# A change to a kernel

A Trainium2 kernel in Tile. Each change is traced through the code before it is run; then its result is given, and at the end why.

## The inputs

The reference program's inputs, by name, type and shape:

~~~text
L0_attn_x: float32 [4, 512, 128]
L0_attn_wq: float32 [128, 128]
L0_attn_wk: float32 [128, 128]
L0_attn_wv: float32 [128, 128]
L0_attn_wgq: float32 [128, 64]
L0_attn_wgk: float32 [128, 64]
L0_attn_wgv: float32 [128, 64]
L0_attn_r_out_w: float32 [64, 128]
L0_attn_gate_local_w: float32 [16, 8]
L0_attn_gate_remote_w: float32 [16, 8]
L0_attn_w_out: float32 [128, 128]
L0_ffn_w_gate: float32 [352, 128]
L0_ffn_w_up: float32 [352, 128]
L0_ffn_w_down: float32 [128, 352]
L1_attn_w_q: float32 [128, 1024]
L1_attn_w_k: float32 [128, 1024]
L1_attn_w_v: float32 [128, 1024]
L1_attn_w_u: float32 [1024, 128]
L1_attn_b_u: float32 [128]
L1_ffn_w1_w: float32 [512, 128]
L1_ffn_w1_s: float32 [512]
L1_ffn_w2_w: float32 [512, 128]
L1_ffn_w2_s: float32 [512]
L1_ffn_h1_w: float32 [512, 512]
L1_ffn_h1_s: float32 [512]
L1_ffn_h2_w: float32 [512, 512]
L1_ffn_h2_s: float32 [512]
L1_ffn_w3_w: float32 [128, 512]
L1_ffn_w3_s: float32 [128]
L2_attn_Wqkv: float32 [128, 384]
L2_attn_Wproj: float32 [128, 128]
L2_attn_lambda_q1: float32 [64]
L2_attn_lambda_k1: float32 [64]
L2_attn_lambda_q2: float32 [64]
L2_attn_lambda_k2: float32 [64]
L2_ffn_Wqkv: float32 [6, 128, 3072]
L2_ffn_q_scale: float32 [6, 64]
L2_ffn_k_scale: float32 [6, 64]
L2_ffn_Wo: float32 [6, 1024, 128]
L2_ffn_ln_g: float32 [6, 128]
L2_ffn_ln_b: float32 [6, 128]
L2_ffn_W1: float32 [6, 128, 682]
L2_ffn_b1: float32 [6, 682]
L2_ffn_W2: float32 [6, 341, 128]
L2_ffn_b2: float32 [6, 128]
L3_attn_A: float32 [128, 16, 16]
L3_attn_Bp: float32 [128, 16]
L3_attn_Cp: float32 [128, 16]
L3_attn_Dp: float32 [128]
L3_attn_Wg: float32 [128, 128]
L3_attn_bg: float32 [128]
L3_attn_gamma: float32 [128]
L3_attn_beta: float32 [128]
L3_ffn_wqkv: float32 [2, 128, 1536]
L3_ffn_q_scale: float32 [2, 64]
L3_ffn_k_scale: float32 [2, 64]
L3_ffn_wo: float32 [2, 512, 128]
L3_ffn_ln_g: float32 [2, 128]
L3_ffn_ln_b: float32 [2, 128]
L3_ffn_w1: float32 [2, 128, 682]
L3_ffn_b1: float32 [2, 682]
L3_ffn_w2: float32 [2, 341, 128]
L3_ffn_b2: float32 [2, 128]
~~~

## The kernel

This version passes the check below. Parts that the changes do not touch are left out, as marked.

~~~python
import math
from contextlib import ExitStack
import numpy as np
import concourse.bass as bass
import concourse.tile as tile
from concourse import mybir
F32 = mybir.dt.float32
BF16 = mybir.dt.bfloat16
AF = mybir.ActivationFunctionType
ALU = mybir.AluOpType
AX = mybir.AxisListType
PSUM = bass.MemoryType.PSUM
DRAM = bass.MemoryType.DRAM
B, S, D = 4, 512, 128
NTOK = B * S
NT = S // 128
# ... lines 17 to 25 left out
class Net:
    def __init__(self, tc, ctx, a, out):
        self.tc, self.nc, self.a, self.out = tc, tc.nc, a, out
        self.ctx, nc = ctx, self.nc
        self.pool = lambda name, bufs=1, **kw: tc.tile_pool(name=name, bufs=bufs, **kw)
        enter = ctx.enter_context
        self.keep = enter(self.pool("keep"))
        self.small = enter(self.pool("small", 4))
        core = self.keep.tile([128, 896], F32, name="core")
        nc.scalar.dma_start(core, a["k_core"])
        self.ident = core[:, 0:128]
        self.mean = core[:, 128:256]
        self.flip = core[:, 256:384]
# ... lines 39 to 44 stand in the diff
        stack = ExitStack()
        pool = stack.enter_context(self.pool("stream"))
        self.xT = pool.tile([128, NTOK], F32, name="xT")
        self.sT = pool.tile([128, NTOK], F32, name="sT")
        for b in range(B):
            self.nc.sync.dma_start(self.tok(self.xT, b), self.tok(src, b))
            if s is not None:
                self.nc.scalar.dma_start(self.tok(self.sT, b), self.tok(s, b))
        return stack
    def scratch(self):
        stack = ExitStack()
        self.tmp = stack.enter_context(self.pool("tmp", 2))
        self.psS, self.psT, self.psM = (stack.enter_context(self.pool(n, 2, space=PSUM)) for n in ("psS", "psT", "psM"))
        return stack
    def shifted(self, yb, pool, bufs):
        nc = self.nc
        hb = pool.tile([128, S], F32, name="hb", tag="hb", bufs=bufs)
        nc.gpsimd.memset(hb[64:128, 0:1], 0.0)
        nc.vector.tensor_copy(hb[0:64, :], yb[0:64, :])
# ... lines 64 to 68 left out
    def load(self, pool, src, shape=None, name=None, tag="", queue=None):
        t = pool.tile(list(shape or src.shape), F32, name=name, tag=tag or name)
        (queue or self.nc.sync).dma_start(t, src)
        return t
    def copy(self, out, in_):
        self.turn ^= 1
        if self.turn:
            self.nc.vector.tensor_copy(out, in_)
        else:
            self.nc.scalar.copy(out, in_)
    def S2(self):
        return self.psS.tile([128, 2, 512], F32, name="S", tag="S")
    def T(self):
        return self.psT.tile([128, 4, 128], F32, name="T", tag="T")
    def M(self):
        return self.psM.tile([128, 512], F32, name="M", tag="M")
    def mm(self, out, lhsT, rhs, start=True, stop=True):
        self.nc.tensor.matmul(out, lhsT, rhs, start=start, stop=stop)
    def transpose(self, out, in_):
        n = in_.shape[0]
        self.nc.tensor.transpose(out, in_, self.ident[:n, :n])
    def layernorm(self, dst, src, gamma=None, beta=None):
        nc = self.nc
        m = self.M()
# ... lines 93 to 108 left out
        bc = self.M()
        for q in range(NT):
            self.mm(bc[:, q * 128 : (q + 1) * 128], self.row[:, q, :], rows)
        if gamma is None:
            nc.vector.tensor_tensor(dst, xc, bc, ALU.mult)
        else:
            nc.vector.scalar_tensor_tensor(xc, xc, gamma, bc, ALU.mult, ALU.mult)
            nc.gpsimd.tensor_scalar(dst, xc, beta, None, ALU.add)
    def norm_x(self):
        for b in range(B):
            self.layernorm(self.tok(self.xn, b), self.tok(self.xT, b))
    def combine(self, b, f, scale=1.0, last=False):
# ... lines 121 to 123 left out
        nc.vector.tensor_tensor(g, g, self.tok(self.sT, b), ALU.mult)
        x = self.tok(self.xT, b)
        nc.gpsimd.tensor_tensor(x, x, g, ALU.add)
        if last:
            nc.sync.dma_start(self.out[:, b * S : (b + 1) * S], x)
    def masked_max(self, out, scores, mask, mx):
        self.nc.vector.tensor_tensor_reduce(
            out=out, in0=scores, in1=mask, scale=1.0, scalar=LOWEST,
            op0=ALU.add, op1=ALU.max, accum_out=mx,
# ... lines 133 to 135 left out
    def local_latent_attention(self):
        nc, a, tok = self.nc, self.a, self.tok
        scale = 1.0 / math.sqrt(8.0)
        with self.pool("l0c") as C, self.pool("l0w", 2) as W:
            wq = self.load(C, a["L0_attn_wq"], name="l0_wq")
            wk = self.load(C, a["L0_attn_wk"], name="l0_wk")
            wv = self.load(C, a["L0_attn_wv"], name="l0_wv")
            wgq = self.load(C, a["L0_attn_wgq"], name="l0_wgq")
# ... lines 144 to 146 left out
            rout = self.load(C, a["L0_attn_r_out_w"], name="l0_rout")
            wout = self.load(C, a["L0_attn_w_out"], name="l0_wout")
            gcol = self.load(C, a["l0_gates"], name="l0_gcol")
# ... lines 150 to 164 left out
            for b in range(B):
                xb = tok(self.xn, b)
                QT = W.tile([128, S], F32, name="l0_QT")
# ... lines 168 to 170 left out
                KT = W.tile([128, S], F32, name="l0_KT")
# ... lines 172 to 178 left out
                V = W.tile([128, NT, 128], F32, name="l0_V")
# ... lines 180 to 218 left out
                for q in range(NT):
# ... lines 220 to 291 left out
                    self.copy(PT, t)
                    o = self.M()
# ... lines 294 to 298 left out
                    nc.vector.tensor_tensor(
                        rem, o[:, 0:64].rearrange("p (h d) -> p h d", d=8),
                        r.unsqueeze(2).to_broadcast([128, 8, 8]), ALU.mult,
# ... lines 302 to 305 left out
                    self.copy(remT, t[0:64, 0, :])
                    o = self.M()
                    self.mm(o[:, 0:128], remT, rout)
                    rg = W.tile([128, 16, 8], F32, name="l0_rg")
                    nc.vector.tensor_tensor(
                        rg, o[:, 0:128].rearrange("p (h d) -> p h d", d=8),
                        gates[:, 16:32].unsqueeze(2).to_broadcast([128, 16, 8]), ALU.mult,
                    )
                    nc.gpsimd.tensor_tensor(mix, mix, rg, ALU.add)
                    t = self.T()
                    self.transpose(t[:, 0, :], mix.rearrange("p h d -> p (h d)"))
                    self.copy(CT[:, qs], t[:, 0, :])
                p = self.M()
                self.mm(p, wout, CT)
                self.copy(tok(self.sT, b), p)
    def fp4(self, pool, q, x, n):
# ... lines 322 to 325 left out
        nc.vector.tensor_scalar(sc, amax, 1.0 / 6.0, 1e-12, ALU.mult, ALU.max)
# ... lines 327 to 329 left out
        nc.vector.tensor_tensor(xs, x, inv.unsqueeze(2).to_broadcast([128, n, 16]), ALU.mult)
# ... lines 331 to 335 left out
        nc.vector.tensor_scalar(acc, mag, 5.0, 2.0, ALU.is_gt, ALU.mult)
        for mid in (3.5, 2.5):
            nc.vector.scalar_tensor_tensor(acc, mag, mid, acc, ALU.is_gt, ALU.add)
        nc.vector.tensor_scalar(low, mag, 1.75, None, ALU.is_gt)
        nc.vector.scalar_tensor_tensor(acc, acc, 2.0, low, ALU.mult, ALU.add)
        for mid in (1.25, 0.75, 0.25):
            nc.vector.scalar_tensor_tensor(acc, mag, mid, acc, ALU.is_gt, ALU.add)
        nc.vector.scalar_tensor_tensor(acc, acc, 0.5, sgn, ALU.mult, ALU.mult)
        nc.gpsimd.tensor_tensor(q, acc, sc.unsqueeze(2).to_broadcast([128, n, 16]), ALU.mult)
    def fp4_swiglu(self):
        nc, a = self.nc, self.a
        with self.pool("f0c") as C, self.pool("f0q", 2) as Q, self.pool("f0w", 2) as W:
            wgu = C.tile([128, 6, 128], F32, name="f0_wgu")
            nc.gpsimd.memset(wgu[96:128, :, :], 0.0)
            for i, w in enumerate((a["L0_ffn_w_gate"], a["L0_ffn_w_up"])):
                nc.sync.dma_start(wgu[:, 3 * i : 3 * i + 2, :], w[0:256].rearrange("(t p) k -> p t k", p=128))
                nc.sync.dma_start(wgu[0:96, 3 * i + 2, :], w[256:352])
            wd = self.load(C, a["L0_ffn_w_down"], name="f0_wd")
# ... lines 354 to 356 left out
            for i in range(2):
                t = self.T().rearrange("p a b -> p (a b)")
                for j, rows in enumerate((128, 128, 96)):
                    self.transpose(t[:, 128 * j : 128 * j + rows], wq[0:rows, 3 * i + j, :])
                self.copy(wguT[:, i, :], t[:, 0:352])
# ... lines 362 to 366 left out
            for j, (k0, rows) in enumerate(ktiles):
                self.transpose(t[0:rows, j, :], dq[:, k0 : k0 + rows])
                self.copy(wdT[0:rows, j, :], t[0:rows, j, :])
            for b in range(B):
                xt = W.tile([128, NT, 128], F32, name="f0_xt")
                t = self.T()
                for q in range(NT):
# ... lines 374 to 379 stand in the diff
                for q in range(NT):
                    self.transpose(t[:, q, :], xq[:, q, :])
                self.copy(xqT, t)
                h = W.tile([128, NT, 352], F32, name="f0_h")
                for q in range(NT):
                    p = self.S2()
                    for i in range(2):
                        self.mm(p[:, i, 0:352], xqT[:, q, :], wguT[:, i, :])
                    sg = W.tile([128, 352], F32, name="f0_sg")
# ... lines 389 to 395 stand in the diff
                    for q in range(NT):
                        self.transpose(t[0:rows, q, :], hq[:, q, k0 : k0 + rows])
                    self.copy(hT[0:rows, j, :], t[0:rows].rearrange("p a b -> p (a b)"))
                p = self.M()
# ... lines 400 to 405 stand in the diff
        tiles = (((0, 3, 0),), ((1, 3, 0),), ((0, 2, 0), (0, 0, 384)), ((1, 2, 0), (1, 0, 384)), ((0, 1, 0), (1, 1, 256)))
        with self.pool("l1c") as C, self.pool("l1w", 2) as W, self.pool("l1p", 4) as PP, \
                self.pool("l1ps", 3, space=PSUM) as PS, self.pool("l1po", 2, space=PSUM) as PO:
            S2 = lambda: PS.tile([128, 2, 512], F32, name="S", tag="S")
            w = C.tile([128, 3072], F32, name="l1_w")
            for i, n in enumerate(("w_q", "w_k", "w_v")):
                nc.sync.dma_start(w[:, 1024 * i : 1024 * (i + 1)], a["L1_attn_" + n])
            wu = self.load(C, a["L1_attn_w_u"].rearrange("(t p) n -> p t n", p=128), name="l1_wu")
            bu = self.load(C, a["l1_bu"], name="l1_bu")
            cmask = self.load(C, a["k_causal"], name="l1_cmask", queue=nc.scalar)
            def values(b):
                V = W.tile([128, NT, 1024], F32, name="l1_V")
                for t in range(NT):
# ... lines 419 to 423 left out
                    self.copy(V[:, t, :], p.rearrange("p a b -> p (a b)"))
                return V
            def project(b, hp):
# ... lines 427 to 429 left out
                QT = PP.tile([128, S], F32, name="l1_QT")
                nc.scalar.mul(QT, p[:, 0, :], -scale)
                KT = PP.tile([128, S], F32, name="l1_KT")
                self.copy(KT, p[:, 1, :])
                return QT, KT
            def softmax(QK, tile_):
                s = S2()
                for u, q, c in tile_:
                    n = 128 * (q + 1)
                    for e in range(2):
                        rows = slice(64 * e, 64 * e + 64)
                        self.mm(s[:, e, c : c + n], QK[u][0][rows, q * 128 : n], QK[u][1][rows, :n])
                P = PP.tile([128, 2, S], F32, name="l1_P")
                k = len(tile_)
                mn = self.stat(4, "l1_mn")
                rs = self.stat(4, "l1_rs")
                for j, (u, q, c) in enumerate(tile_):
                    n = 128 * (q + 1)
                    for e in range(2):
                        i = k * e + j
                        nc.vector.tensor_tensor_reduce(
                            out=P[:, e, c : c + n], in0=s[:, e, c : c + n], in1=cmask[:, S - n :], scale=1.0,
                            scalar=-LOWEST, op0=ALU.add, op1=ALU.min, accum_out=mn[:, i : i + 1],
# ... lines 453 to 460 left out
                if tile_[0][1] == 2:
                    for j, (u, q, c) in enumerate(tile_):
                        n = 128 * (q + 1)
                        Pj = P[:, :, c : c + n]
                        nc.gpsimd.tensor_tensor(Pj, Pj, rv[:, :, j : j + 1].to_broadcast([128, 2, n]), ALU.mult)
                else:
                    Pj = P.rearrange("p e (j n) -> p (e j) n", j=k)
                    nc.gpsimd.tensor_tensor(
                        Pj, Pj, r[:, 0 : 2 * k].unsqueeze(2).to_broadcast([128, 2 * k, S // k]), ALU.mult
                    )
                return P
            def turn(P, PT, tile_):
# ... lines 473 to 477 left out
                for u, q, c in tile_:
                    self.copy(PT[u][:, :, 0 : q + 1, 128 * q : 128 * q + 128], tv[:, :, c // 128 : c // 128 + q + 1, :])
            def weigh(PT, V, OT, hp):
                o = PO.tile([128, S], F32, name="o", tag="o")
                for k in range(NT):
                    for e in range(2):
                        h = 2 * hp + e
                        nc.tensor.matmul(
                            o[64 * e : 64 * e + 64, 128 * k :], V[:, k, 64 * h : 64 * h + 64], PT[:, e, k, 128 * k :],
                            start=k == 0, stop=True, skip_group_check=k > 0,
                        )
                self.copy(OT[:, hp, :], o)
# ... lines 490 to 494 left out
            units = [(b, g, i) for b in range(B) for g in range(4) for i in range(5)]
# ... lines 496 to 501 left out
            for i in range(len(units) + 2):
# ... lines 503 to 507 left out
                if i >= 2:
                    b, g, t = units[i - 2]
                    if t == 0:
                        PT = [PP.tile([128, 2, NT, S], F32, name="l1_PT", bufs=3) for _ in range(2)]
# ... lines 512 to 517 left out
    def ternary_ffn(self):
        nc, a = self.nc, self.a
        with self.pool("f1c") as C, self.pool("f1w", 2) as W:
            w1 = self.load(C, a["l1_w1T"], name="f1_w1")
            w2 = self.load(C, a["l1_w2T"], name="f1_w2")
            h1 = self.load(C, a["l1_h1T"].rearrange("(t p) o -> p t o", p=128), name="f1_h1")
            h2 = self.load(C, a["l1_h2T"].rearrange("(t p) o -> p t o", p=128), name="f1_h2")
            w3 = self.load(C, a["l1_w3T"].rearrange("(t p) o -> p t o", p=128), name="f1_w3")
            sc = self.load(C, a["l1_scales"], name="f1_sc")
            for b in range(B):
                xb = self.tok(self.xn, b)
                h = W.tile([128, 4, S], F32, name="f1_ha")
                for t in range(4):
# ... lines 531 to 535 left out
                    nc.vector.scalar_tensor_tensor(h[:, t, :], p[:, 1, :], sc[:, 4 + t : 5 + t], z, ALU.mult, ALU.mult)
                for i, w in enumerate((h1, h2)):
                    g = W.tile([128, 4, S], F32, name=f"f1_h{i}")
                    for t in range(4):
                        p = self.M()
# ... lines 541 to 545 left out
                p = self.M()
# ... lines 547 to 549 left out
    def diff_attention(self):
        with ExitStack() as stack:
            pool = lambda name, bufs=1, **kw: stack.enter_context(self.pool(name, bufs, **kw))
# ... lines 553 to 556 left out
            for i in range(5):
# ... lines 558 to 562 left out
                merge(run)
            d.project()
    def transformer(self, pre, depth, heads, window, consts):
        with ExitStack() as stack:
            pool = lambda name, bufs=1, **kw: stack.enter_context(self.pool(pre + name, bufs, **kw))
# ... lines 568 to 570 left out
            t.exp_tables()
            rows = [(l, b) for l in range(depth) for b in range(B)]
            for i in range(len(rows) + 2):
                run = []
                for n, make in enumerate((t.queries_keys, t.attention, t.feed_forward)):
# ... lines 576 to 678 stand in the diff
                p = self.M()
                self.mm(p, wg, xb)
                xg = W.tile([128, 16, 32], F32, name="l3_xg")
                nc.scalar.activation(xg.rearrange("p c u -> p (c u)"), p, AF.Sigmoid, bias=cols[:, 1:2])
                back = W.tile([128, 16, 32], F32, name="l3_back")
                nc.vector.tensor_tensor(back[:, :, ::-1], xg, xb.rearrange("p (c u) -> p c u", u=32), ALU.mult)
# ... lines 685 to 727 stand in the diff
                self.copy(ys[:, 16 * i : 16 * i + 16, :], y[i])
            for b in range(B):
                yb = W.tile([128, S], F32, name="l3_y")
                nc.vector.transpose(yb, ys[:, :, 16 * b : 16 * b + 16].rearrange("p r c -> p c r"))
                self.layernorm(self.tok(self.sT, b), yb, cols[:, 2:3], cols[:, 3:4])
    def run(self):
        with self.stream(self.a["xT"]):
# ... lines 735 to 742 stand in the diff
                self.ternary_ffn()
                self.norm_x()
            self.diff_attention()
            dram = self.ctx.enter_context(self.pool("dram", space=DRAM))
            away = [dram.tile([128, NTOK], F32, name=n) for n in ("away_x", "away_s")]
# ... lines 748 to 750 left out
        with self.stream(*away):
            with self.scratch():
                for b in range(B):
# ... lines 754 to 756 left out
            self.transformer("l3", consts="k_l3", **L3F)
            with self.scratch():
                for b in range(B):
                    self.combine(b, self.tok(self.xn, b), last=True)
def merge(run):
    run, totals = [g for g, _ in run], [t for _, t in run]
    done = [0.0] * len(run)
    while run:
        i = min(range(len(run)), key=lambda k: done[k])
        try:
            done[i] += next(run[i]) / totals[i]
        except StopIteration:
            del run[i], done[i], totals[i]
class _DiffAttention:
    BANKS = (((0, 0, 0),), ((1, 0, 0),), ((0, 1, 0), (0, 3, 384)), ((1, 1, 0), (1, 3, 384)), ((0, 2, 0), (1, 2, 256)))
    def __init__(self, net, C, W, PP, PS, PO, DR):
        self.net, self.nc, self.W, self.PP, self.PS, self.PO, self.DR = net, net.nc, W, PP, PS, PO, DR
        nc, a = net.nc, net.a
        dense = net.load(C, a["L2_attn_Wqkv"], name="l2_dense")
# ... lines 776 to 778 left out
        self.wp = net.load(C, a["L2_attn_Wproj"], name="l2_wp")
        k = net.load(C, a["k_diff"], name="l2_k", queue=nc.scalar)
# ... lines 781 to 784 left out
        nc.vector.tensor_copy(self.identb, net.ident)
        lv = C.tile([128, 4, 64], F32, name="l2_lv")
        for i, n in enumerate(("q1", "k1", "q2", "k2")):
            nc.scalar.dma_start(
                lv[:, i, :], a["L2_attn_lambda_" + n].rearrange("(o n) -> o n", o=1).to_broadcast([128, 64])
            )
        prod = C.tile([128, 2, 64], F32, name="l2_prod")
        for i in range(2):
            nc.vector.tensor_tensor(prod[:, i, :], lv[:, 2 * i, :], lv[:, 2 * i + 1, :], ALU.mult)
        lsum = C.tile([128, 2], F32, name="l2_lsum")
        nc.vector.tensor_reduce(lsum, prod, axis=AX.X, op=ALU.add)
# ... lines 796 to 799 left out
        nc.vector.tensor_scalar(self.neg_lam, self.neg_lam, -LAMBDA_INIT, None, ALU.add)
        self.att = C.tile([128, B, NT, 128], F32, name="l2_att")
# ... lines 802 to 804 left out
    def mask(self, out):
        self.nc.tensor.matmul(out, self.identb, self.later, start=False, stop=True, skip_group_check=True)
    def maxima(self, quarter):
        net, nc, W = self.net, self.nc, self.W
        xn = net.xn.rearrange("p (b s) -> p b s", b=B)
        s0 = 128 * quarter
        QT = W.tile([128, 128, 32], F32, name="l2_QT")
        KT = W.tile([128, 128, 8], F32, name="l2_KT")
        VT = W.tile([128, 128, 8], F32, name="l2_VT")
        for j0 in (32, 40, 0, 8, 16, 24):
            p = self.S2()
            for j in range(8):
                for b in range(B):
# ... lines 818 to 821 left out
            dst, j1 = (QT, j0) if j0 < 32 else (KT if j0 < 40 else VT, 0)
            dst = dst[:, :, j1 : j1 + 8].rearrange("p s j -> p j s")
            p = p.rearrange("p a (j s) -> p (a j) s", s=128)
            if j0 < 32:
                net.copy(dst, p)
            else:
                nc.scalar.activation(dst, p, AF.Identity, bias=self.ones)
            yield 1
        QT = QT.rearrange("p s j -> p (s j)")
        KT = KT.rearrange("p s j -> p (s j)")
        VT = VT.rearrange("p s j -> p (s j)")
        V = W.tile([128, 8, 128], F32, name="l2_V")
# ... lines 834 to 877 left out
    def outputs(self, quarter):
        net, nc = self.net, self.nc
        QT, KT, V = self.made.pop(quarter)
# ... lines 881 to 956 left out
class _Transformer:
    def __init__(self, net, pre, heads, window, pools, consts):
        self.net, self.nc, self.a, self.pre = net, net.nc, net.a, pre
        self.heads, self.W, self.inner = heads, window, heads * 64
# ... lines 961 to 963 left out
        self.PS, self.PM, C, self.TB, self.WT, self.QK, self.VP, self.PP, self.TP = pools
        nc, a = self.nc, self.a
        self.T = 4 if self.split else 2
        self.NU = self.T * 64 // window
        self.cols = net.load(C, a[pre + "cols"], name=pre + "_cols")
# ... lines 969 to 988 left out
    def M(self):
        return self.PM.tile([128, 512], F32, name="M", tag="M")
# ... lines 991 to 1018 left out
    def ff_weights(self, l):
        if ("ff", l) not in self.weights:
            nc, a, pre, WT = self.nc, self.a, self.pre, self.WT
# ... lines 1022 to 1032 left out
        net, nc, W = self.net, self.nc, self.W
# ... lines 1034 to 1102 left out
        W, odd = self.W, S // 2
# ... lines 1104 to 1106 left out
    def scores(self, qk, gp, tp, j):
        net, nc, W, T = self.net, self.nc, self.W, self.T
# ... lines 1109 to 1112 left out
        for t in range(T):
            for g in range(2):
                for h in range(2):
                    for bl in range(self.NB):
                        for e in range(2):
# ... lines 1118 to 1122 left out
                            net.nc.tensor.matmul(
# ... lines 1124 to 1126 left out
                                tile_position=(r.start, W * bl),
# ... lines 1128 to 1130 left out
        flat = s.rearrange("p e (n k) -> p (e n) k", k=2 * W)
        mx = net.stat(n, "mx")
        nc.vector.tensor_reduce(mx, flat, axis=AX.X, op=ALU.max)
# ... lines 1134 to 1147 left out
    def weighted(self, P, r, vo, ve, tp, j, OT):
        net, nc, W, T = self.net, self.nc, self.W, self.T
# ... lines 1150 to 1183 left out
        else:
            nc.vector.tensor_tensor(
                On.rearrange("p n e d -> p (n e) d"), o.rearrange("p (n d) -> p n d", d=64),
                r.unsqueeze(2).to_broadcast([128, 4 * T, 64]), ALU.mult,
            )
        t = (self.S2() if self.split else self.M().unsqueeze(1)).rearrange("p a (b q) -> p (a b) q", q=128)
# ... lines 1190 to 1193 left out
        for g in range(2):
            nc.scalar.copy(ov[:, j, g], tv[:, g])
        yield 0.9 if self.split else 0.45
    def attention(self, l, b):
# ... lines 1198 to 1203 left out
        for i in range(len(units) + 1):
            if i < len(units):
                gp, tp, j = units[i]
                P = yield from self.scores(qk, gp, tp, j)
                if j == 0:
                    ve = self.ve[gp if self.split else tp]
                    vo = yield from self.values(self.part("v", l, gp), hb, tp, ve)
                    OT = self.TP.tile([128, 4, 128 * self.T], F32, name=self.pre + "_OT", bufs=1)
                ready[i] = (*P, vo, ve, tp, j, OT)
            if i:
                yield from self.weighted(*ready[i - 1])
                gp, tp, j = units[i - 1]
                if j == 1:
                    o = ready[i - 1][-1]
                    wo = self.part("o", l, gp)
                    p = self.M()[:, 0 : 128 * self.T]
                    for t in range(4):
                        net.mm(p, wo[:, t, :], o[:, t, :], t == 0, t == 3)
                        yield 0.86 if self.split else 0.43
                    ys = yb[:, 128 * self.T * tp : 128 * self.T * (tp + 1)]
                    nc.vector.tensor_tensor(ys, ys, p, ALU.add)
    def feed_forward(self, l, b):
# ... lines 1226 to 1231 left out
        sq = self.TP.tile([128, S], F32, name="ffg", bufs=1)
        nc.scalar.activation(sq, p[:, 0, :], AF.Square)
        yield 0.86
        net.mm(p[:, 1, :], net.mean, sq)
        rstd = self.TP.tile([128, S], F32, name="ffu", bufs=3)
        nc.scalar.activation(rstd, p[:, 1, :], AF.Ln, bias=net.eps)
        nc.scalar.activation(rstd, rstd, AF.Exp, scale=-0.5)
        nc.vector.tensor_tensor(hb, p[:, 0, :], rstd, ALU.mult)
        nc.vector.tensor_scalar(hb, hb, self.col(l, 0), self.col(l, 1), ALU.mult, ALU.add)
        yield 0.86
        u = []
        for j, (k0, rows) in enumerate(HID_TILES):
# ... lines 1244 to 1246 left out
            g = self.TP.tile([128, S], F32, name="ffg", bufs=1)
            nc.scalar.activation(g[0:rows], p[0:rows, 1, :], AF.Gelu, bias=self.col(l, 5 + j)[0:rows])
            u.append(self.TP.tile([128, S], F32, name="ffu", bufs=3))
            nc.vector.scalar_tensor_tensor(
                u[j][0:rows], p[0:rows, 0, :], self.col(l, 2 + j)[0:rows], g[0:rows], ALU.add, ALU.mult
            )
        self.exp_tables()
        yield 5.2
        p = self.M()
        for j, (k0, rows) in enumerate(HID_TILES):
            net.mm(p, w2[0:rows, j, :], u[j][0:rows], j == 0, j == 2)
        nc.vector.scalar_tensor_tensor(yb, p, self.col(l, 8), yb, ALU.add, ALU.add)
        yield 2.6
def _constants():
    f = np.float32
    p = np.arange(128)[:, None]
# ... lines 1263 to 1266 left out
    c["k_core"] = np.concatenate(
        [np.eye(128), np.full((128, 128), 1.0 / 128), np.eye(128)[::-1], rows.reshape(128, 512)], 1
    )
    j = np.arange(160)[None]
    band = np.where((j > p) & (j <= p + 32), 0.0, NEG)
    n = np.arange(64)[None]
    lmask = [np.where(n <= (q * 128 + p) // 8, 0.0, NEG) for q in range(NT)]
    hm = (p // 8 == np.arange(16)[None]).astype(f)
    hl = (p % 64 // 8 == np.arange(8)[None]).astype(f)
    c["k_l0"] = np.concatenate([band, *lmask, hm, hl], 1)
# ... lines 1277 to 1285 stand in the diff
        spread = np.zeros((128, 128), f)
        for r in range(4):
            sel[32 * r : 32 * r + 32, r] = 1.0
            spread[r::32, 32 * r : 32 * r + 32] = 1.0
        cen = np.eye(128) - 1.0 / 128
        block, i = np.arange(128) // w, np.arange(128)[:, None] % w
        j = np.arange(w)[None]
        mask = np.zeros((128, NT, 2, 2, w), f)
        for q in range(NT):
            for blk in range(128 // w):
                rows = block == blk
                own, before = (0, 1) if blk % 2 == 0 else (1, 0)
                mask[rows, q, :, own] = np.where(j <= i, 0.0, MASKED)[rows][:, None]
                seen = (j >= i) & (q + blk > 0)
                mask[rows, q, :, before] = np.where(seen, 0.0, MASKED)[rows][:, None]
        c["k_" + name] = np.concatenate([sel, spread, cen, mask.reshape(128, -1)], 1)
        c["k_rot_" + name] = _rotary(w // 2, w)
    return {k: np.ascontiguousarray(v, dtype=f) for k, v in c.items()}
def _rotary(per_power, window):
    f = np.float32
    half = np.arange(0, 64, 2, dtype=f)
    inv_freq = (f(1.0) / f(10000.0) ** (half / f(64))).astype(f)
    t = np.arange(S, dtype=f)
    freqs = (t[:, None] * inv_freq[None]).astype(f)
    base = ((half + f(0.4 * 64)) / f(1.4 * 64)).astype(f)
    power = ((t - f(S // 2)) / f(per_power)).astype(f)
    scale = base[None].astype(np.float64) ** power[:, None].astype(np.float64)
    cos, sin = np.cos(freqs.astype(np.float64)), np.sin(freqs.astype(np.float64))
    order = t.astype(int).reshape(-1, 2, window).transpose(1, 0, 2).reshape(-1)
    q = [cos * scale, cos * scale, sin * scale, -sin * scale]
    k = [x[order] for x in (cos / scale, cos / scale, sin / scale, -sin / scale)]
    tabs = np.stack(q + k).transpose(2, 0, 1).astype(f)
    return np.concatenate([tabs] * 4, 0)
def _columns(qs, ks, g, bln, b1, b2):
    out = []
    for l in range(qs.shape[0]):
        out += [g[l], bln[l]]
        for o in (0, HID):
            for k0, rows in HID_TILES:
                out.append(np.concatenate([b1[l, o + k0 : o + k0 + rows], np.zeros(128 - rows, b1.dtype)]))
# ... lines 1326 to 1328 left out
    return np.stack(out, 1)
def _halves(w, heads, even_first):
    n = heads * 64
    h, r, d = np.arange(heads // 4)[:, None, None], np.arange(4)[None, :, None], np.arange(32)[None, None]
    order = []
    for g in range(heads // 4):
        for i in range(2):
            for half in range(2):
                order.append((i * n + (4 * g + r) * 64 + 32 * half + d).reshape(-1))
    v = 2 * n + np.arange(n).reshape(heads // 8, 8, 64)
    for part in v:
        order += [part[0::2].reshape(-1), part[1::2].reshape(-1)] if even_first else [part.reshape(-1)]
    return w[:, :, np.concatenate(order)]
def _layout(i):
    i = {k: np.asarray(v) for k, v in i.items()}
    a = _constants()
    a["xT"] = i["L0_attn_x"].reshape(NTOK, D).T
    for n in ("wq", "wk", "wv", "wgq", "wgk", "wgv", "r_out_w", "w_out"):
        a["L0_attn_" + n] = i["L0_attn_" + n]
    a["l0_gates"] = np.stack([i["L0_attn_gate_local_w"].reshape(128), i["L0_attn_gate_remote_w"].reshape(128)], 1)
# ... lines 1349 to 1352 left out
    a["l1_bu"] = i["L1_attn_b_u"].reshape(128, 1)
    for n in ("w1", "w2", "h1", "h2", "w3"):
        a[f"l1_{n}T"] = i[f"L1_ffn_{n}_w"].T
    a["l1_scales"] = np.concatenate(
        [i[f"L1_ffn_{n}_s"].reshape(-1, 128).T for n in ("w1", "w2", "h1", "h2", "w3")], 1
# ... lines 1358 to 1360 left out
    for pre, src, names in (
        ("l2", "L2_ffn_", ("Wqkv", "Wo", "W1", "W2")),
        ("l3", "L3_ffn_", ("wqkv", "wo", "w1", "w2")),
    ):
        for dst, n in zip(("Wqkv", "Wo", "W1", "W2"), names):
            a[pre + dst] = i[src + n]
        a[pre + "Wqkv"] = _halves(a[pre + "Wqkv"], (L2F if pre == "l2" else L3F)["heads"], pre == "l2")
# ... lines 1368 to 1374 stand in the diff
    return {k: np.ascontiguousarray(v) for k, v in a.items()}
def kernel(**inputs):
    import concourse.bacc as bacc
    from concourse.bass_utils import run_bass_kernel_spmd
    nc = bacc.Bacc("TRN2", target_bir_lowering=False, num_devices=1)
    arrays, aps = {}, {}
    for name, v in _layout(inputs).items():
        arrays["in_" + name] = v
        aps[name] = nc.dram_tensor("in_" + name, v.shape, mybir.dt.from_np(v.dtype), kind="ExternalInput").ap()
# ... lines 1384 to 1387 left out
    return np.ascontiguousarray(r.results[0]["out_xT"].T).reshape(B, S, D)
~~~

## The check

Each version is built for the chip and then run in the instruction-level simulator with its race detector on. The run must end, and the outputs must be finite and agree with the reference within bounds. A version can fail by a data race, a semaphore race, a deadlock, NaN or inf, wrong values, a read of memory that it has not written, or a refusal by the build. The simulator fills memory that was never written with NaN and refuses most reads of bytes that still belong to an earlier tile. Tile gives a tile its slot at its first write; tiles of one tag take their slots in the order in which the code first writes them, while other ready work may be reordered; a deadlock over slots is found when the kernel is built. The race detector takes semaphore waits and drains, with what follows from them, as order. Queue order serves between TensorE's matmuls and transposes, except in the row-tile case below; on another engine it does not order a compute instruction's write after an earlier compute instruction's read, whatever the distance. It also counts as data races, when nothing orders them, two engines on one PSUM bank and 32-partition quadrant, reads included; two matmuls from different row tiles of one tiling mode into one bank and quadrant; and two Pool instructions in which different Q7 cores both read or both write the same 16 partitions, the cores being counted from each operand's start partition. A wait on an engine's compute instruction covers its earlier compute instructions. Most reads of SBUF or PSUM bytes last written under another tensor's name are refused, padding included.

## Change 1, to the kernel above

~~~diff
--- before.py
+++ after.py
@@ -39,6 +39,8 @@
         self.row = core[0:4, 384:896].rearrange("k (q p) -> k q p", q=4)
         self.eps = self.keep.tile([128, 1], F32, name="eps")
         nc.vector.memset(self.eps, 1e-5)
+        self.nothing = self.keep.tile([128, 512], BF16, name="nothing")
+        nc.gpsimd.memset(self.nothing, 0.0)
         self.xn = self.keep.tile([128, NTOK], F32, name="xn")
         self.turn = 0
     def stream(self, src, s=None):
@@ -374,6 +376,7 @@
                     self.transpose(t[:, q, :], self.tok(self.xn, b)[:, q * 128 : (q + 1) * 128])
                 self.copy(xt, t)
                 xq = W.tile([128, NT, 128], F32, name="f0_xq")
+                yield 1
                 self.fp4(Q, xq.rearrange("p t (c k) -> p (t c) k", k=16), xt.rearrange("p t (c k) -> p (t c) k", k=16), 32)
                 xqT = W.tile([128, NT, 128], F32, name="f0_xqT")
                 t = self.T()
@@ -389,7 +392,9 @@
                     nc.scalar.activation(sg, p[:, 0, 0:352], AF.Silu)
                     nc.vector.tensor_tensor(h[:, q, :], p[:, 1, 0:352], sg, ALU.mult)
                 hq = W.tile([128, NT, 352], F32, name="f0_hq")
+                yield 2
                 self.fp4(Q, hq.rearrange("p t (c k) -> p (t c) k", k=16), h.rearrange("p t (c k) -> p (t c) k", k=16), 88)
+                yield 1
                 hT = W.tile([128, 3, S], F32, name="f0_hT")
                 for j, (k0, rows) in enumerate(ktiles):
                     t = self.T()
@@ -400,6 +405,7 @@
                 for j, (k0, rows) in enumerate(ktiles):
                     self.mm(p, wdT[0:rows, j, :], hT[0:rows, j, :], j == 0, j == 2)
                 self.combine(b, p)
+                yield 2
     def causal_attention(self):
         nc, a, tok = self.nc, self.a, self.tok
         scale = 1.0 / 64.0
@@ -576,103 +582,102 @@
                     if 0 <= i - n < len(rows):
                         run.append((make(*rows[i - n]), t.weights_of[n]))
                 merge(run)
-    def chunk_operators(self):
+    def blocks(self, out, lhsT, rhs, start=True):
+        for i in range(4):
+            h = slice(32 * i, 32 * i + 32)
+            self.nc.tensor.matmul(
+                out[h], lhsT[h], rhs[h], start=start, stop=True, skip_group_check=not start, tile_position=(32 * i, 32 * i)
+            )
+    def chunk_operators(self, H):
         nc, a = self.nc, self.a
         dram = self.ctx.enter_context(self.pool("l3d", 1, space=DRAM))
         self.l3 = {
             n: dram.tile(shape, F32, name="l3_" + n)
-            for n, shape in (("pows", [4, 128, 2048]), ("LW", [128, 2048]), ("LV", [128, 2048]), ("taps", [128, 64]))
+            for n, shape in (("pows", [4, 128, 512]), ("LW", [128, 1024]), ("LV", [128, 1024]), ("taps", [128, 64]))
         }
-        with self.pool("l3h") as H, self.pool("l3a", 2) as A:
-            cols = self.load(H, a["l3_cols"], name="l3_cols0")
-            blk = self.load(H, a["k_blk8"], name="l3_blk", queue=nc.scalar)
-            p1 = A.tile([128, 16, 128], F32, name="l3_pow")
-            nc.gpsimd.memset(p1, 0.0)
-            av = a["L3_attn_A"].rearrange("(a r g) n m -> a r n g m", a=4, r=2)
-            for e in range(8):
-                nc.sync.dma_start(p1[16 * e : 16 * e + 16, :, 16 * e : 16 * e + 16], av[e % 4, e // 4])
-            bc = H.tile([128, 2, 16], F32, name="l3_bc")
-            nc.sync.dma_start(bc, a["l3_bc"])
-            p1T = A.tile([128, 16, 128], F32, name="l3_powT")
-            for g in range(0, 16, 4):
-                t = self.T()
-                for j in range(4):
-                    self.transpose(t[:, j, :], p1[:, g + j, :])
-                self.copy(p1T[:, g : g + 4, :], t)
-            W = H.tile([128, 16, 32], F32, name="l3_W")
-            V = H.tile([128, 16, 32], F32, name="l3_V")
-            nc.vector.tensor_copy(W[:, :, 0], bc[:, 0, :])
-            p = self.M()
+        cols = self.load(H, a["l3_cols"], name="l3_cols0")
+        half = self.load(H, a["k_half"], name="l3_half", queue=nc.scalar)
+        tile_ = lambda name, bufs=1: H.tile([128, 16, 32], F32, name=name, bufs=bufs)
+        flat = lambda t: t.rearrange("p g m -> p (g m)")
+        p1 = tile_("l3_pow", 2)
+        nc.gpsimd.memset(p1, 0.0)
+        av = a["L3_attn_A"].rearrange("(a r g) n m -> a r n g m", a=4, r=2)
+        for e in range(8):
+            i = e % 2
+            nc.sync.dma_start(p1[16 * e : 16 * e + 16, :, 16 * i : 16 * i + 16], av[e // 2, i])
+        bc = H.tile([128, 2, 16], F32, name="l3_bc")
+        nc.sync.dma_start(bc, a["l3_bc"])
+        W, V = tile_("l3_W"), tile_("l3_V")
+        nc.vector.tensor_copy(W[:, :, 0], bc[:, 0, :])
+        m = 1
+        while True:
+            p1T = tile_("l3_powT", 2)
+            nc.vector.transpose(flat(p1T), flat(p1))
+            yield 1
+            if m == 1:
+                p = self.M()
+                for g in range(16):
+                    self.blocks(p[:, g : g + 1], p1T[:, g, :], bc[:, 1, g : g + 1])
+                nc.vector.tensor_copy(V[:, :, 0], p[:, 0:16])
+            if m < 32:
+                p = self.M().rearrange("p (i g u) -> p i g u", i=2, g=16)
+                for g in range(16):
+                    self.blocks(p[:, 0, g, 0:m], p1[:, g, :], W[:, g, 0:m])
+                    self.blocks(p[:, 1, g, 0:m], p1T[:, g, :], V[:, g, 0:m])
+                for i, x in enumerate((W, V)):
+                    self.copy(x[:, :, m : 2 * m], p[:, i, :, 0:m])
+                yield 1
+            m *= 2
+            p2 = tile_("l3_pow", 2)
+            p = self.M().rearrange("p (g m) -> p g m", g=16)
             for g in range(16):
-                self.mm(p[:, g : g + 1], p1T[:, g, :], bc[:, 1, g : g + 1])
-            nc.vector.tensor_copy(V[:, :, 0], p[:, 0:16])
-            m = 1
-            while m < 256:
-                if m < 32:
-                    p = self.M().rearrange("p (i g u) -> p i g u", i=2, g=16)
-                    for g in range(16):
-                        self.mm(p[:, 0, g, 0:m], p1[:, g, :], W[:, g, 0:m])
-                        self.mm(p[:, 1, g, 0:m], p1T[:, g, :], V[:, g, 0:m])
-                    for i, x in enumerate((W, V)):
-                        self.copy(x[:, :, m : 2 * m], p[:, i, :, 0:m])
-                m *= 2
-                p2 = A.tile([128, 16, 128], F32, name="l3_pow")
-                p2T = A.tile([128, 16, 128], F32, name="l3_powT") if m < 256 else None
-                for g0 in range(0, 16, 4):
-                    for dst, l, rhs in ((p2, p1T, p1), (p2T, p1, p1T)):
-                        if dst is None:
-                            continue
-                        t = self.T()
-                        for j in range(4):
-                            self.mm(t[:, j, :], l[:, g0 + j, :], rhs[:, g0 + j, :])
-                        self.copy(dst[:, g0 : g0 + 4, :], t)
-                p1, p1T = p2, p2T
-                if m >= 32:
-                    nc.sync.dma_start(self.l3["pows"][(32, 64, 128, 256).index(m)], p1.rearrange("p g m -> p (g m)"))
-            mine = H.tile([128, 4, 128], F32, name="l3_mine")
-            for i in range(4):
-                nc.vector.tensor_scalar(mine[:, i, :], self.ident, blk[:, 8 + i : 9 + i], None, ALU.mult)
-            LW = H.tile([128, 16, 128], F32, name="l3_LW0")
-            for g0 in range(0, 16, 4):
-                t = self.T()
-                for g in range(g0, g0 + 4):
-                    for i in range(4):
-                        self.mm(t[32 * i : 32 * i + 32, g - g0, :], W[:, g, :], mine[:, i, :])
-                self.copy(LW[:, g0 : g0 + 4, :], t)
-            nc.sync.dma_start(self.l3["LW"], LW.rearrange("p g m -> p (g m)"))
-            LV = H.tile([128, 16, 4, 32], F32, name="l3_LV0")
-            for i in range(4):
-                nc.vector.tensor_scalar(LV[:, :, i, :], V, blk[:, 8 + i : 9 + i], None, ALU.mult)
-            nc.sync.dma_start(self.l3["LV"], LV.rearrange("p g i t -> p (g i t)"))
-            cm = H.tile([128, 16, 128], F32, name="l3_cm")
-            nc.gpsimd.memset(cm, 0.0)
-            own = bass.AP(cm.tensor, cm.offset, [list(cm.ap[0]), [129, 16], [16, 8]])
-            nc.vector.tensor_tensor(
-                own, blk[:, 0:8].unsqueeze(1).to_broadcast([128, 16, 8]), bc[:, 1, :].unsqueeze(2).to_broadcast([128, 16, 8]),
-                ALU.mult,
-            )
-            p = self.M()
-            for g in range(16):
-                self.mm(p[:, 0:32], cm[:, g, :], W[:, g, :], g == 0, g == 15)
-            h = H.tile([128, 64], F32, name="l3_h")
-            nc.gpsimd.memset(h, 0.0)
-            nc.vector.tensor_copy(h[:, 32:63], p[:, 1:32])
-            nc.vector.tensor_scalar(h[:, 31:32], p[:, 0:1], cols[:, 0:1], 1.0, ALU.add, ALU.add)
-            nc.sync.dma_start(self.l3["taps"], h)
+                self.blocks(p[:, g, :], p1T[:, g, :], p1[:, g, :])
+            self.copy(p2, p)
+            p1 = p2
+            if m >= 32:
+                nc.sync.dma_start(self.l3["pows"][(32, 64, 128, 256).index(m)], flat(p1))
+            yield 1
+            if m == 256:
+                break
+        WT = tile_("l3_WT")
+        nc.vector.transpose(flat(WT), flat(W))
+        LW = H.tile([128, 16, 2, 2, 16], F32, name="l3_LW0")
+        nc.gpsimd.memset(LW, 0.0)
+        LV = H.tile([128, 16, 2, 32], F32, name="l3_LV0")
+        C = tile_("l3_C")
+        nc.gpsimd.memset(C, 0.0)
+        for i in range(2):
+            nc.vector.tensor_copy(LW[:, :, i, i, :], WT[:, :, 16 * i : 16 * i + 16])
+            nc.vector.tensor_scalar(LV[:, :, i, :], V, half[:, i : i + 1], None, ALU.mult)
+            own = bass.AP(C.tensor, C.offset + 16 * i, [list(C.ap[0]), [33, 16]])
+            nc.vector.tensor_scalar(own, bc[:, 1, :], half[:, i : i + 1], None, ALU.mult)
+        nc.sync.dma_start(self.l3["LW"], LW.rearrange("p g i j n -> p (g i j n)"))
+        nc.sync.dma_start(self.l3["LV"], LV.rearrange("p g i t -> p (g i t)"))
+        yield 1
+        p = self.M()[:, 0:32]
+        nc.tensor.matmul(p, self.ident, self.nothing[:, 0:32], start=True, stop=True)
+        for g in range(16):
+            self.blocks(p, C[:, g, :], W[:, g, :], start=False)
+        h = H.tile([128, 64], F32, name="l3_h")
+        nc.gpsimd.memset(h, 0.0)
+        nc.vector.tensor_copy(h[:, 32:63], p[:, 1:32])
+        nc.vector.tensor_scalar(h[:, 31:32], p[:, 0:1], cols[:, 0:1], 1.0, ALU.add, ALU.add)
+        nc.sync.dma_start(self.l3["taps"], h)
+        yield 1
     def recurrence(self):
         nc, a, l3 = self.nc, self.a, self.l3
         with self.pool("l3c") as C, self.pool("l3w", 2) as W:
             cols = self.load(C, a["l3_cols"], name="l3_cols")
             wg = self.load(C, a["l3_WgT"], name="l3_wg")
+            LW = self.load(C, l3["LW"], name="l3_LW").rearrange("p (g i m) -> p g i m", g=16, i=2)
             taps = C.tile([128, 32, 32], F32, name="l3_taps")
             for i in range(4):
                 nc.scalar.dma_start(
                     taps[32 * i : 32 * i + 32],
                     bass.AP(l3["taps"].tensor, l3["taps"].offset + 2048 * i, [[1, 32], [64, 32], [1, 32]]),
                 )
-            LW = self.load(C, l3["LW"], name="l3_LW").rearrange("p (g m) -> p g m", g=16)
             pows = [self.load(C, l3["pows"][k], name=f"l3_pow{k}").rearrange("p (g m) -> p g m", g=16) for k in range(4)]
-            LV = self.load(C, l3["LV"], name="l3_LV").rearrange("p (g m) -> p g m", g=16)
+            LV = self.load(C, l3["LV"], name="l3_LV").rearrange("p (g i m) -> p g i m", g=16, i=2)
             x = C.tile([128, 64, 32], F32, name="l3_x")
             for b in range(B):
                 xb = self.tok(self.xn, b)
@@ -685,43 +690,38 @@
                 nc.vector.transpose(
                     x[:, 16 * b : 16 * b + 16, :].rearrange("p c r -> p (c r)"), back.rearrange("p c u -> p (c u)")
                 )
+            def zeroed(banks):
+                for p in banks:
+                    nc.tensor.matmul(p, self.nothing[:, 0:128], self.nothing, start=True, stop=True)
             state = C.tile([128, 16, 4, 16], F32, name="l3_state")
             for g0 in (0, 8):
-                t = self.T().rearrange("p a q -> p (a q)").rearrange("p (g n) -> p g n", g=8)
+                t = self.T().rearrange("p a q -> p (a q)")
+                zeroed([t])
+                t = t.rearrange("p (g n) -> p g n", g=8)
                 for g in range(g0, g0 + 8):
                     for i in range(2):
-                        h = slice(64 * i, 64 * i + 64)
-                        self.mm(t[h, g - g0, :], LW[:, g, h], x[:, :, 16 * i + g])
+                        self.blocks(t[:, g - g0, :], LW[:, g, i, :], x[:, :, 16 * i + g], start=False)
                 self.copy(state[:, g0 : g0 + 8].rearrange("p g b c -> p g (b c)"), t)
-            zero = C.tile([128, 512], BF16, name="l3_zero")
-            nc.gpsimd.memset(zero, 0.0)
             y = []
             for i in range(2):
                 t = self.S2()
-                for e in range(2):
-                    nc.tensor.matmul(t[:, e, :], zero[:, 0:128], zero, start=True, stop=True)
+                zeroed([t[:, e, :] for e in range(2)])
                 y.append(t.rearrange("p e n -> p (e n)").rearrange("p (g n) -> p g n", g=16))
             for k in range(4):
                 n = 16 - 2**k
                 for g0 in (0, 8):
                     t = self.T().rearrange("p a q -> p (a q)").rearrange("p (g b c) -> p g b c", g=8, b=B)
                     for g in range(g0, g0 + 8):
-                        self.mm(t[:, g - g0, :, 0:n], pows[k][:, g, :], state[:, g, :, 0:n])
+                        self.blocks(t[:, g - g0, :, 0:n], pows[k][:, g, :], state[:, g, :, 0:n])
                     s = state[:, g0 : g0 + 8, :, 16 - n :].rearrange("p g b c -> p (g b) c")
                     nc.vector.tensor_tensor(s, s, t.rearrange("p g b c -> p (g b) c")[:, :, 0:n], ALU.add)
                 for r in range(8 * k, 8 * k + 8):
-                    for i in range(4):
-                        h = slice(32 * i, 32 * i + 32)
-                        nc.tensor.matmul(
-                            y[r // 16][h, r % 16, :], taps[h, r, :], x[h, :, r], start=False, stop=True,
-                            skip_group_check=True, tile_position=(32 * i, 32 * i),
-                        )
+                    self.blocks(y[r // 16][:, r % 16, :], taps[:, r, :], x[:, :, r], start=False)
             for i in range(2):
-                h = slice(64 * i, 64 * i + 64)
                 for g in range(16):
-                    nc.tensor.matmul(
-                        y[i][:, g, :].rearrange("p (b c) -> p b c", b=B)[:, :, 1:16], LV[h, g, :], state[h, g, :, 0:15],
-                        start=False, stop=True, skip_group_check=True,
+                    self.blocks(
+                        y[i][:, g, :].rearrange("p (b c) -> p b c", b=B)[:, :, 1:16], LV[:, g, i, :], state[:, g, :, 0:15],
+                        start=False,
                     )
             ys = C.tile([128, 32, 64], F32, name="l3_ys")
             for i in range(2):
@@ -735,8 +735,8 @@
             with self.scratch():
                 self.norm_x()
                 self.local_latent_attention()
-                self.chunk_operators()
-                self.fp4_swiglu()
+                with self.pool("l3h") as H:
+                    merge([(self.chunk_operators(H), 24), (self.fp4_swiglu(), 24)])
                 self.norm_x()
             self.causal_attention()
             with self.scratch():
@@ -1277,9 +1277,7 @@
     tri = np.where(np.arange(128)[None] <= p, 0.0, NEG)
     c["k_causal"] = np.concatenate([np.zeros((128, 384)), -tri], 1)
     c["k_diff"] = np.concatenate([np.where(np.arange(128)[None] <= p, 0.0, MASKED), (p % 32 == 8).astype(f)], 1)
-    c["k_blk8"] = np.concatenate(
-        [2 * (p // 16 % 4) + p // 64 == np.arange(8)[None], p // 16 % 4 == np.arange(4)[None]], 1
-    ).astype(f)
+    c["k_half"] = (p // 16 % 2 == np.arange(2)[None]).astype(f)
     for name, t in (("l2", L2F), ("l3", L3F)):
         w = t["window"]
         sel = np.zeros((128, 32), f)
@@ -1368,7 +1366,7 @@
         a[pre + "cols"] = _columns(*(i[src + n] for n in ("q_scale", "k_scale", "ln_g", "ln_b", "b1", "b2")))
     a["L3_attn_A"] = i["L3_attn_A"]
     a["l3_bc"] = np.stack(
-        [i["L3_attn_" + n].reshape(4, 2, 16, 16).transpose(1, 0, 3, 2).reshape(128, 16) for n in ("Bp", "Cp")], 1
+        [i["L3_attn_" + n].reshape(8, 16, 16).transpose(0, 2, 1).reshape(128, 16) for n in ("Bp", "Cp")], 1
     )
     a["l3_cols"] = np.stack([i["L3_attn_" + n] for n in ("Dp", "bg", "gamma", "beta")], 1)
     a["l3_WgT"] = i["L3_attn_Wg"].T
~~~

### Trace

1. Inventory, in diff order.
- `__init__`: new `nothing`, BF16 [128,512], in pool `keep`, with a Pool memset.
- `fp4_swiglu`: gains yields 1, 2, 1, 2 per `b`, becoming a generator.
- `blocks`: new helper, four matmuls at tile positions (32i, 32i).
- `chunk_operators(H)`: 32-wide operators instead of 128-wide; tags `l3_pow` and `l3_powT` with 2 slots; new `l3_WT`, `l3_C`, `l3_half`; DRAM shapes [4,128,512] and [128,1024].
- `recurrence`: LW and LV gain an `i` axis, `zeroed` replaces `zero`, and the LW, pows, taps and LV products go through `blocks`.
- `run`: the two generators are merged inside pool `l3h`.
- Host: `k_half` replaces `k_blk8`, and `l3_bc` has a new order.

2. Host order and A. `reshape(8,16,16).transpose(0,2,1)` puts head 16e+g, state n, at partition 16e+n, column g. The A loads use `av[e // 2, i]` with i = e%2: head 32(e//2)+16i+g. At e=0 this is heads 0..15, at e=5 heads 80..95, at e=7 heads 112..127. These agree with 16e+g. Columns are 16i..16i+15, so each 32-partition quadrant holds two diagonal 16-blocks. The Pool memset writes the rest of `p1`.

3. Do the powers stay right under `nc.vector.transpose`? The Trainium skill says the Vector transpose works in independent 32×32 blocks. `flat(p1)` is [128,512], 16 blocks per quadrant, each one g. Thus `p1T[:, g, :]` is the per-quadrant transpose. `blocks(..., p1T, p1)` gives A·A. Trips: m=1 to 2, then 16 to 32 stores index 0, 128 to 256 stores index 3 and breaks. W[:, :, m:2m] ends at 32 on the m=16 trip. Each `l3_pow` tile has its readers before the tile two later is written. This closes.

4. Can `blocks` race on a bank and quadrant? Row tile 32i writes only `out[h]`, partitions 32i..32i+31, so no two row tiles share a quadrant. With start=True, flags clear over one bank and quadrant, but those outputs are complete after one matmul each, so bit clearing loses nothing. At m=16 the pair `p[:, 0, g, 0:16]` and `p[:, 1, g, 0:16]` spans exactly 2×16×16 = 512 fp32, one bank. Evacuation reads are on Vector or Scalar after the matmuls, with Tile dependencies. Closed.

5. LW, LV and C contents. WT[32a+t, g, 16i+n] = W[32a+16i+n, g, t]. LW[:, g, i, i, :] takes it and the Pool memset zeroes the off halves. With rhs `x[:, :, 16*i+g]`, channel 32a+16i+g contributes to state partition 32a+16i+n. Both i add into one slot, so accumulation is needed: `zeroed([t])` first writes all 512 columns with zeros, clearing and then setting the bits; the following start=False calls add. LV is masked by `half`, output is `y[i][32a+t, g]`, n=15 columns per batch. C's pattern has offset 16i and step 33: g=0 at column 0+16i of row 0, g=7 at column 7+16i of row 7, g=15 at column 15+16i of row 15, at most flat element 511. All stays inside 512 elements. The values hold.

6. Reloads: LW is 16·2·32 = 1024 columns, LV 1024, pows 16·32 = 512; DRAM tiles and rearranges match. The taps store and its read pattern keep shape [128,64].

7. Does the merge make a slot deadlock? Chunk yields: five trips of 3, three trips of 2, then 2, giving 23 against a weight of 24; the weight only steers the choice. Swiglu yields 6·4 = 24. Is a PSUM tile open over a yield? In swiglu the yields stand after `copy(xt, t)`, after the last S2 use, before the hT transposes, and after `combine`. In chunk every M tile is copied out before its yield, and `p` for the taps is read before the last yield. So M, T and S never hold an open tile of one generator while the other asks. SBUF tags of the two are in separate pools, and `f0*` closes in its own generator before `l3h`. Closed.

8. Space: `l3h` holds about 4+4+2+2+2+4+4+2 = 24 KiB and small tiles, now beside `f0*`. The inner tiles of `fp4` are left out, so a total cannot be formed; with, at a guess, five wide tags of 5.6 KiB in two slots plus `f0w` near 50 KiB, the sum looks well below 208 KiB.

9. New operands of TensorE. `zeroed` uses `self.nothing[:, 0:128]` with `self.nothing`, both BF16, both written by the Pool memset. `blocks` uses F32 with F32 everywhere: p1, W, V, bc, C, x, state and taps are F32. One call is different:
`nc.tensor.matmul(p, self.ident, self.nothing[:, 0:32], start=True, stop=True)`.
`self.ident` is a slice of `core`, declared F32; `self.nothing` is BF16. The stationary operand is fp32 and the moving one bf16.

10. Is that pair legal? Shapes are fine: 128×128 against 128×32, output 32 columns of M. The bytes are written. The dtype pair is the question. The Trainium skill treats fp32 weights apart from the rest: Fast Weight Load is on only when the input dtype is not FP32, one input dtype for the pass. It does not state a rule for mixed pairs. An fp32 matmul loads its weights itself in fp32 fashion, while a bf16 moving stream belongs to the ordinary path, so one instruction cannot serve both. No other printed matmul mixes the two; `mask` uses `identb`, copied from `net.ident` into another tile before its use with `later`. That copy suggests the dtypes need to match, though it does not prove it.

11. If the pair were accepted, the product would be exact zero and the taps accumulation `blocks(p, C..., start=False)` over 16 g would be right, as with step 5. The change would then be sound.

12. Weighing. Layout, bit state, row tiles, slot order and reloads hold. The one access not closed is the fp32 by bf16 matmul, which is met on every schedule while the kernel is being built. The forecast is that the build refuses it; the doubt is that no stated rule was available to settle the mixed pair.

Verdict before the run: the build refuses it (chance of passing: 36 in 100).

### Result

The version was refused by the build.

~~~text
AssertionError: matmul: lhsT has dtype dt.float32 and rhs dt.bfloat16; when either input is float32 or float32r both must have the same dtype (the compiler back end fails NEFF generation with NCC_IBIR034 "Mixing of 32-bit and non-32-bit Matmult inputs not supported"); tensor_copy one operand into a tile of the other's dtype
  line 1384, in kernel: Net(tc, ctx, aps, out).run()
  line 739, in run: merge([(self.chunk_operators(H), 24), (self.fp4_swiglu(), 24)])
  line 767, in merge: done[i] += next(run[i]) / totals[i]
  line 658, in chunk_operators: nc.tensor.matmul(p, self.ident, self.nothing[:, 0:32], start=True, stop=True)
~~~

## Trying a fix

Steps 9, 10 and 12 of the trace found this fault. In NCC_IBIR034, the `dt.float32` `lhsT` is `self.ident`; the `dt.bfloat16` `rhs` is `self.nothing[:, 0:32]`, at line 658. A repair needs one dtype; `self.nothing[:, 0:128]` supplies it, as in `zeroed`.

~~~diff
--- before.py
+++ after.py
@@ -656,5 +656,5 @@
         yield 1
         p = self.M()[:, 0:32]
-        nc.tensor.matmul(p, self.ident, self.nothing[:, 0:32], start=True, stop=True)
+        nc.tensor.matmul(p, self.nothing[:, 0:128], self.nothing[:, 0:32], start=True, stop=True)
         for g in range(16):
             self.blocks(p, C[:, g, :], W[:, g, :], start=False)
~~~

Both operands become BF16 zeros, with shapes 128 by 128 and 128 by 32, so all 128 partitions and 32 columns are still written with zero before the taps accumulate. No tile or byte of space is added. The other printed matmuls pair equal dtypes. The remaining doubt is a second fault hidden behind the build stop, such as the interleaved pool lifetimes or the space total; the traced layout and bit state favour a pass. Chance of passing: 82 in 100.

The patched version was refused by the build.

~~~text
ValueError: Not enough space for pool "l2t" with 44 kb per partition, max_allocated=0 in MemoryType.SB. There was 43.5625 kb per partition left
  Pool allocated at kernel.py:573
  line 1383, in kernel: with tile.TileContext(nc) as tc, ExitStack() as ctx:
~~~

### A second try, on top of the first

The run shows that the first fault is gone; one that it hid now shows. The message asks 44 KB per partition for `l2t` and finds 43.5625, a shortage of 0.4375 KB. Line 573 is the `pool` lambda in `transformer`. The change put `self.nothing` into `keep`, which stays open there: 512 BF16 columns at 2 bytes are 1 KB. Before, `zero` held that 1 KB only in `l3c`, opened after this transformer. Without the new tile 44.5625 KB remain. The repair can end the zeros' lifetime with their users: the taps product in `chunk_operators` and `zeroed` in `recurrence`. A 128-column tile in `l3h` and a 512-column one in `l3c` do so. Halving the tile in `keep` would leave 44.0625 KB, but would break the 512-column `rhs` of `zeroed`.

~~~diff
--- before.py
+++ after.py
@@ -40,6 +40,4 @@
         self.eps = self.keep.tile([128, 1], F32, name="eps")
         nc.vector.memset(self.eps, 1e-5)
-        self.nothing = self.keep.tile([128, 512], BF16, name="nothing")
-        nc.gpsimd.memset(self.nothing, 0.0)
         self.xn = self.keep.tile([128, NTOK], F32, name="xn")
         self.turn = 0
@@ -656,5 +654,7 @@
         yield 1
         p = self.M()[:, 0:32]
-        nc.tensor.matmul(p, self.nothing[:, 0:128], self.nothing[:, 0:32], start=True, stop=True)
+        nothing = H.tile([128, 128], BF16, name="l3_nothing")
+        nc.gpsimd.memset(nothing, 0.0)
+        nc.tensor.matmul(p, nothing, nothing[:, 0:32], start=True, stop=True)
         for g in range(16):
             self.blocks(p, C[:, g, :], W[:, g, :], start=False)
@@ -691,7 +691,9 @@
                     x[:, 16 * b : 16 * b + 16, :].rearrange("p c r -> p (c r)"), back.rearrange("p c u -> p (c u)")
                 )
+            zero = C.tile([128, 512], BF16, name="l3_zero")
+            nc.gpsimd.memset(zero, 0.0)
             def zeroed(banks):
                 for p in banks:
-                    nc.tensor.matmul(p, self.nothing[:, 0:128], self.nothing, start=True, stop=True)
+                    nc.tensor.matmul(p, zero[:, 0:128], zero, start=True, stop=True)
             state = C.tile([128, 16, 4, 16], F32, name="l3_state")
             for g0 in (0, 8):
~~~

With 1 KB back, `l2t` has 44.5625 KB for its 44. The `l3h` phase pays 0.25 KB where `keep` paid 1, and `l3c` pays the 1 KB that `keep` held, so neither phase grows. Each zero tile is written by Pool before TensorE reads it, and shapes and dtypes stay as before. The remaining risk is a fault that only the simulator shows, after two build refusals, in the quadrant products or the merge; it weighs less than the restored space. Chance of passing: 85 in 100.

The patched version passed the check.

The run confirms that both build refusals are gone; it was not a run on a chip. The patch cures both faults and keeps the merge, the 32-wide blocks and the exact zeros. It gives up only the single shared tile, for a second Pool memset. By the message's figures, the 128-column tile in `keep` would take 0.25 KB and still leave 44.3125 KB for `l2t`; whether a pool opened after `l2t` would still fit was not tried. That "other printed matmuls pair equal dtypes" rested partly on left-out declarations, such as that of `later`. That `l3c` opens after this transformer also rested on left-out lines, for the calls of `recurrence` and of the `l2` transformer are not printed.

## Why change 1 failed

Two build rules decide. The first comes from the message: a matmul with a float32 or float32r input needs both inputs of that dtype, whatever their values. Before the change, the only matmuls of the bfloat16 zeros, in `recurrence`, used `zero` on both sides.

The second is about space: an SBUF pool that stays open takes its bytes from every SBUF pool opened later. `keep` is entered on the kernel's own stack, so a tile there counts in phases that never read it. Before the change, the zeros ended with `l3c`. The dtype assertion fires while the code is traced and so hid the space refusal.

On a chip. The build refuses this version, so no program exists and nothing reaches a chip.

The trace in hindsight. The forecast of a refusal by the build was right. Steps 9 and 10 decided it, by comparing the dtypes of both operands of each new matmul.

Step 8 looked for space only in the merged phase and left out `nothing`. It should have followed that tile from `keep` into the transformer, where the first patched version was refused. Its "five wide tags of 5.6 KiB" is also off: a [4, 352] F32 row is 5632 bytes, 5.5 KiB. The count of five rested on left-out lines of `fp4` and is one too many.

Step 10 read "one input dtype for the pass" into the Trainium skill, whose condition for Fast Weight Load is 128 weights and an input dtype other than FP32; that is no rule on pairing the two operands. Its "one instruction cannot serve both" was a guess at the mechanism; the message bears out only that the build refuses the mix.

Step 11 said that with the pair accepted "The change would then be sound"; the space refusal shows otherwise. The patched version keeps the layouts, `blocks` and the merge, and passes the check.

To carry over. When a change adds a matmul or swaps one of its operands, trace both operands to their tile declarations and compare dtypes: if either is float32 or float32r, the build refuses the matmul unless both have that same dtype, even if one side is all zeros. When it adds a tile with a new tag to a pool, or moves one there, add its bytes, times its `bufs`, to the space total of every phase during which that pool is open, not only of those that use the tile.
